# A change to a kernel

A Trainium2 kernel in raw Bass. Each change is traced through the code before it is run; then its result is given, and at the end why.

## The kernel

This version passes the check below. Parts that the changes do not touch are left out, as marked.

~~~python
from contextlib import ExitStack
import numpy as np
import concourse.bass as bass
from concourse import mybir
F32 = mybir.dt.float32
F16 = mybir.dt.float16
ALU = mybir.AluOpType
ACT = mybir.ActivationFunctionType
AX_X = mybir.AxisListType.X
P = 128
B, T, C = 32, 64, 256
J, CTX = 1601, 192
# ... lines 13 to 15 left out
NPAIR = B // 2
# ... lines 17 to 22 left out
DI, DS, DC = 512, 16, 4
KD = DI // P
# ... lines 25 to 27 left out
def bank(psum, i, n=512):
    return psum[:, 512 * i:512 * i + n]
class LayerNorm:
    def __init__(self, nc, ctx, tag, X, ident, psum, xT, nhalf):
        def sb(name, shape):
            return ctx.enter_context(nc.sbuf_tensor(f"{tag}_{name}", shape, F32))
        def sem(name):
            return ctx.enter_context(nc.semaphore(f"{tag}_{name}"))
        self.X, self.ident, self.psum, self.xT, self.nhalf = X, ident, psum, xT, nhalf
# ... lines 37 to 49 left out
    def vector(self, dve):
        st = self.stats
        with dve.Fori(0, NPAIR) as n:
            dve.bn_stats(st[:, bass.ds(n, 1), :].rearrange("p a s -> p (a s)"),
                         self.X[:, bass.ds(n, 1), :].rearrange("p a c -> p (a c)")).then_inc(self.stats_done, 1)
# ... lines 55 to 59 left out
        dve.scalar_tensor_tensor(self.rstd[:, :], self.diff[:, :], 0.25, self.diff[:, :], ALU.mult,
                                 ALU.mult).then_inc(self.stats_done, 1)
        dve.wait_ge(self.stats_done, NPAIR + 4)
        dve.tensor_scalar(self.mean[:, :], self.mean[:, :], 0.5, None, ALU.mult).then_inc(self.stats_done, 1)
# ... lines 64 to 72 left out
        dve.tensor_tensor(self.xn[:, :, :], self.xn[:, :, :],
                          self.rstd[:, :][:, :, None].to_broadcast([P, NPAIR, C]),
                          ALU.mult).then_inc(self.normed, 1)
    def gpsimd(self, pool):
        pool.wait_ge(self.var_done, 1)
        pool.tensor_tensor(self.rstd[:, :], self.var[:, :], self.nhalf[:, :], ALU.pow).then_inc(self.rstd_done, 1)
    def tensor(self, pe):
        pe.wait_ge(self.normed, 1)
        for g in range(NPAIR // 2):
            if g >= 2:
                pe.wait_ge(self.kept, g - 1)
            for n in range(2):
                for k in range(2):
                    ins = pe.transpose(bank(self.psum, g % 2)[:, (2 * n + k) * P:(2 * n + k + 1) * P],
                                       self.xn[:, 2 * g + n, k * P:(k + 1) * P], self.ident[:, :])
            ins.then_inc(self.turned, 1)
    def scalar(self, act):
        for g in range(NPAIR // 2):
            act.wait_ge(self.turned, g + 1)
            act.activation(self.xT[:, :, 2 * g * P:(2 * g + 2) * P].rearrange("p k (n t) -> p k n t", n=2),
                           bank(self.psum, g % 2).rearrange("p (n k t) -> p k n t", n=2, k=2),
                           ACT.Copy).then_inc(self.kept, 1)
def build(nc, a, out):
    with ExitStack() as top:
        def sem(name):
            return top.enter_context(nc.semaphore(name))
        def tensor_in(ctx):
            def sb(name, shape, dt=F32):
                return ctx.enter_context(nc.sbuf_tensor(name, shape, dt))
            return sb
        sb = tensor_in(top)
        psum = top.enter_context(nc.psum_tensor("psum", [P, 8 * 512], F32))
        X = sb("X", [P, NPAIR, C])
        ident = sb("ident", [P, P])
        nhalf = sb("nhalf", [P, NPAIR])
        xT = sb("xT", [P, 2, B * T + 2 * PAIR_TOK])
        attention(nc, a, sem, tensor_in, psum, X, ident, nhalf, xT)
        state_space(nc, a, sem, tensor_in, psum, X, ident, nhalf, xT)
        experts(nc, a, out, sem, tensor_in, psum, X, ident, nhalf, xT)
def attention(nc, a, sem, tensor_in, psum, X, ident, nhalf, xT):
    with ExitStack() as ctx:
        sb = tensor_in(ctx)
        Wq = sb("Wq", [P, 2, H * DK])
        WkS = sb("WkS", [P, HP, 2, 2 * P])
        Wvp = sb("Wvp", [P, 3 * HP, C])
        with ExitStack() as cs:
            sbs = tensor_in(cs)
            WvS = sbs("WvS", [P, HP, 3, P])
            Wpr = sbs("Wpr", [P, HP, C])
            bpr = sbs("bpr", [P, C])
# ... lines 123 to 125 left out
            ln = LayerNorm(nc, cs, "ln1", X, ident, psum, xT, nhalf)
            block = cs.enter_context(nc.Block())
            @block.sync
            def _(sp):
                sp.dma_start(X[:, :, :], a["x"].rearrange("(n p) c -> p n c", p=P)).then_inc(x_in, 16)
                sp.dma_start(ident[:, :], a["ident"]).then_inc(x_in, 16)
                sp.dma_start(bpr[:, :], a["bproj"].partition_broadcast(P)).then_inc(bias_in, 16)
                sp.dma_start(WvS[:, :, :, :], a["WvS"]).then_inc(w_in, 16)
                sp.dma_start(Wpr[:, :, :], a["Wproj"].rearrange("(g p) n -> p g n", p=P)).then_inc(w_in, 16)
                sp.dma_start(Wq[:, :, :], a["Wq"].rearrange("(k p) n -> p k n", p=P)).then_inc(w_in, 16)
                sp.dma_start(WkS[:, :, :, :], a["WkS"]).then_inc(w_in, 16)
                sp.wait_ge(w_in, 64)
            @block.vector
            def _(dve):
                dve.memset(nhalf[:, :], -0.5).then_inc(half_set, 1)
                dve.wait_ge(x_in, 32)
                ln.vector(dve)
                dve.wait_ge(bias_in, 16)
                dve.wait_ge(ln.normed, 1)
                dve.tensor_tensor(X[:, :, :], X[:, :, :], bpr[:, :][:, None, :].to_broadcast([P, NPAIR, C]), ALU.add)
            @block.gpsimd
            def _(pool):
                pool.wait_ge(half_set, 1)
                ln.gpsimd(pool)
                pool.wait_ge(ln.kept, 1)
                pool.tensor_copy(xT[:, :, B * T:B * T + PAIR_TOK], xT[:, :, 0:PAIR_TOK]).then_inc(wrap, 1)
            @block.tensor
            def _(pe):
                pe.wait_ge(x_in, 32)
                ln.tensor(pe)
                pe.wait_ge(w_in, 64)
                for g in range(HP):
                    for s in range(3):
                        n = 3 * g + s
                        if n >= 2:
                            pe.wait_ge(wvp_kept, n - 1)
                        pe.matmul(bank(psum, 2 + n % 2, C), WvS[:, g, s, :], Wpr[:, g, :],
                                  start=True, stop=True).then_inc(wvp_done, 1)
            @block.scalar
            def _(act):
                ln.scalar(act)
                for g in range(HP):
                    for s in range(3):
                        n = 3 * g + s
                        act.wait_ge(wvp_done, n + 1)
                        act.activation(Wvp[:, 2 * g + s if s < 2 else H + g, :], bank(psum, 2 + n % 2, C),
                                       ACT.Copy).then_inc(wvp_kept, 1)
# ... lines 173 to 216 left out
        GROUPS = [(0, 4), (4, 8), (8, 12), (12, 13)]
        block = ctx.enter_context(nc.Block())
# ... lines 219 to 221 left out
        def _(sp):
            with sp.Fori(0, NPAIR // 2) as i:
                for u in range(2):
                    for b in range(2):
# ... lines 226 to 230 left out
                        half = 7 * CTX
# ... lines 232 to 244 left out
        def _(pool):
            pool.sem_inc(stage_free[0], 1)
            pool.sem_inc(ctx_ready, CTX_AHEAD)
# ... lines 248 to 284 left out
        def _(pe):
# ... lines 286 to 310 left out
            with pe.Fori(0, NPAIR // 2) as i:
                for u in range(2):
# ... lines 313 to 315 left out
                    def score(t, chunks, u=u, at=at):
# ... lines 317 to 324 left out
                        for c in chunks:
                            lo, hi = 512 * c, min(J, 512 * (c + 1))
# ... lines 327 to 333 left out
                    def turn(t, g, at=at):
                        if g == 0:
                            pe.wait_ge(expd, at(16, t + 1))
                        pe.wait_ge(lo_kept, at(64, 4 * t + g - 1) + LO_AHEAD)
                        lo, hi = GROUPS[g]
                        for n in range(lo, hi):
                            w = P if n < JT else JR
                            ins = pe.transpose(psT[g % 2][0:w, (n - lo) * P:(n - lo + 1) * P],
                                               prob[:, n * P:n * P + w], ident[:, :])
                        ins.then_inc(turned, 1)
# ... lines 344 to 361 left out
                    def project(chunks, first=False, last=False):
                        for n, k in enumerate(chunks):
                            ins = pe.matmul(psP, OT[:, k, :], Wvp[:, k, :],
                                            start=(first and n == 0), stop=(last and n == len(chunks) - 1))
                        if last:
                            ins.then_inc(projected, 1)
# ... lines 368 to 403 left out
        def _(act):
            act.sem_inc(o_kept, AHEAD)
            def q_copy(half, v):
                act.wait_ge(q_done, v)
                act.activation(qT[:, 4 * half:4 * half + 4, :], psM.rearrange("p (g t) -> p g t", g=4),
                               ACT.Copy).then_inc(q_kept, 1)
# ... lines 410 to 420 left out
            with act.Fori(0, NPAIR // 2) as i:
                for u in range(2):
# ... lines 423 to 428 left out
                    def high(t, at=at):
                        for g, (lo, hi) in enumerate(GROUPS):
                            act.wait_ge(turned, at(64, 4 * t + g + 1))
                            w = P if g < 3 else JR
                            act.activation(pT[0][0:w, lo:hi, :],
                                           psT[g % 2][0:w, 0:(hi - lo) * P].rearrange("p (n h) -> p n h", h=P),
                                           ACT.Copy).then_inc(hi_kept, 1)
                    def sum_low(t, at=at):
                        act.wait_ge(summed, at(16, t + 1))
                        act.wait_ge(recip, at(16, t + 1))
                        act.activation(Olo[:, :], psO[:, CTX:2 * CTX], ACT.Copy,
                                       scale=rden[:, t % 2:t % 2 + 1]).then_inc(olo_kept, 1)
                    def o_copy(t, at=at):
# ... lines 442 to 449 left out
                        act.activation(OT[C1:P, H + tt, tok], psM[C1:P, P + T:2 * P], ACT.Copy).then_inc(o_kept, 1)
# ... lines 451 to 468 left out
        def _(dve):
            dve.sem_inc(normed, AHEAD)
            dve.sem_inc(x_added, 1)
            dve.sem_inc(lo_kept, LO_AHEAD)
            def qk_low(g, dst, v):
                dve.wait_ge(qk_hi, v)
                for c in range(2):
                    hi, lo = (dst[:, s, :, 2 * g * T:(2 * g + 2) * T].rearrange("p b (h t) -> p h b t", h=2)
# ... lines 477 to 482 left out
            with dve.Fori(0, NPAIR // 2) as i:
                for u in range(2):
# ... lines 485 to 487 left out
                    def maximum(t, at=at):
# ... lines 489 to 494 left out
                        dve.tensor_scalar(nb[:, t % 2:t % 2 + 1], mx[:, m:m + 1], mx[:, m + 1:m + 2], -SCALE,
                                          ALU.max, ALU.mult).then_inc(biased, 1)
                    def low(t, at=at):
                        for g, (lo, hi) in enumerate(GROUPS):
                            dve.wait_ge(hi_kept, at(64, 4 * t + g + 1))
                            w = P if g < 3 else JR
                            dve.tensor_tensor(pT[1][0:w, lo:hi, :],
                                              psT[g % 2][0:w, 0:(hi - lo) * P].rearrange("p (n h) -> p n h", h=P),
                                              pT[0][0:w, lo:hi, :], ALU.subtract).then_inc(lo_kept, 1)
                    def reciprocal(t, at=at):
                        dve.wait_ge(expd, at(16, t + 1))
                        dve.reciprocal(rden[:, t % 2:t % 2 + 1], den[:, t % 2:t % 2 + 1]).then_inc(recip, 1)
# ... lines 507 to 527 left out
                    xp = X[:, bass.ds(pair, 1), :].rearrange("p a c -> p (a c)")
                    dve.tensor_tensor(xp, psP, xp, ALU.add).then_inc(x_added, 1)
def norm_phase(nc, tag, sem, tensor_in, psum, X, ident, nhalf, xT):
    with ExitStack() as ctx:
        ln = LayerNorm(nc, ctx, tag, X, ident, psum, xT, nhalf)
        block = ctx.enter_context(nc.Block())
        @block.vector
        def _(dve):
            ln.vector(dve)
        @block.gpsimd
        def _(pool):
            ln.gpsimd(pool)
            pool.wait_ge(ln.kept, 1)
            pool.tensor_copy(xT[:, :, B * T:], xT[:, :, 0:2 * PAIR_TOK]).then_inc(ln.centred, 1)
        @block.tensor
        def _(pe):
            ln.tensor(pe)
        @block.scalar
        def _(act):
            ln.scalar(act)
def state_space(nc, a, sem, tensor_in, psum, X, ident, nhalf, xT):
    norm_phase(nc, "ln2", sem, tensor_in, psum, X, ident, nhalf, xT)
    GB = P // DS
    NG = B // GB
# ... lines 552 to 557 stand in the diff
        zs = sb("zs", [P, KD, B * T])
        Xtm = sb("Xtm", [P, NG * TB, DI], F16)
# ... lines 560 to 594 stand in the diff
            @block.sync
            def _(sp):
                sp.dma_start(Win[:, :, :], a["WinT"].rearrange("(k p) n -> p k n", p=P)).then_inc(ss_in, 16)
                with nc.allow_non_contiguous_dma(reason="small parameters"):
# ... lines 599 to 711 stand in the diff
        dec = sb("dec", [P, NG, T])
        Bb = sb("Bb", [P, NG, T])
        decb = sb("decb", [P, NG, 8])
        Bbb = sb("Bbb", [P, NG, 8])
        LC = sb("LC", [P, NG, 8 * 9 * GB])
        h1 = [sb(f"h1_{g}", [P, DI]) for g in range(NG)]
        h2 = [sb(f"h2_{g}", [P, DI]) for g in range(NG)]
        hs = [[sb(f"hs_{g}_{n}", [P, DI]) for n in range(2)] for g in range(NG)]
        BT = 8 * GB
        ysb = sb("ysb", [BT, NG, DI])
        yb = sb("yb", [P, NG, KD, 8, GB])
        psU = [bank(psum, n) for n in range(3)]
        psT = bank(psum, 3)
# ... lines 725 to 730 stand in the diff
        cleared = sem("cleared")
        lc_done = sem("lc_done")
        u_done = sem("ss_u_done")
        h1_done = sem("h1_done")
        h2_done = sem("h2_done")
        clipped = sem("clipped")
        y_done = sem("ss_y_done")
        ysb_kept = sem("ysb_kept")
        y_turned = sem("y_turned")
        yb_kept = sem("yb_kept")
        gated = sem("gated")
        y_ready = sem("y_ready")
        out_done = sem("ss_out_done")
        x2_added = sem("x2_added")
        block = ctx.enter_context(nc.Block())
        @block.sync
# ... lines 747 to 752 stand in the diff
            for g in range(NG):
                dve.memset(hs[g][1][:, :], 0.0).then_inc(clipped, 1)
            dve.memset(psum[0:BT, 4 * 512:8 * 512], 0.0).then_inc(cleared, 1)
            n = [0]
            def step(ins):
                ins.then_inc(dt_step, 1)
                n[0] += 1
            def last():
                dve.wait_ge(dt_step, n[0])
            step(dve.tensor_scalar(w[0][:, :], ABC[:, 2, :, :].rearrange("p g t -> p (g t)"), 0.0, None, ALU.min))
# ... lines 763 to 765 left out
            step(dve.reciprocal(w[3][:, :], w[2][:, :]))
            last()
            step(dve.tensor_tensor(w[4][:, :], w[1][:, :], w[3][:, :], ALU.mult))
            last()
            step(dve.tensor_tensor(w[5][:, :], w[4][:, :], w[4][:, :], ALU.mult))
            last()
            step(dve.tensor_scalar(w[2][:, :], w[5][:, :], 1.0 / 9, 1.0 / 7, ALU.mult, ALU.add))
            last()
            step(dve.tensor_tensor(w[3][:, :], w[2][:, :], w[5][:, :], ALU.mult))
            last()
            step(dve.scalar_tensor_tensor(w[2][:, :], w[3][:, :], 1.0 / 5, w[5][:, :], ALU.add, ALU.mult))
            last()
            step(dve.scalar_tensor_tensor(w[3][:, :], w[2][:, :], 1.0 / 3, w[5][:, :], ALU.add, ALU.mult))
            last()
            step(dve.scalar_tensor_tensor(w[2][:, :], w[3][:, :], 1.0, w[4][:, :], ALU.add, ALU.mult))
# ... lines 781 to 793 left out
            with dve.Fori(0, TB) as i:
# ... lines 795 to 800 left out
                def own_c(half, i=i):
                    lc = LC[:, :, :].rearrange("p g (t r) -> p g t r", r=9 * GB)[:, :, 4 * half:4 * half + 4, 0:GB]
                    dve.tensor_tensor(lc, ABC[:, 1, :, bass.ds(i * 8 + 4 * half, 4)][:, :, :, None].to_broadcast([P, NG, 4, GB]),
                                      m8[:, :][:, None, None, :].to_broadcast([P, NG, 4, GB]),
                                      ALU.mult).then_inc(lc_done, 1)
# ... lines 806 to 820 left out
            for p in range(NPAIR):
                dve.wait_ge(out_done, p + 1)
                dve.tensor_tensor(X[:, p, :], psW[p % 2], X[:, p, :], ALU.add).then_inc(x2_added, 1)
        @block.scalar
        def _(act):
            act.sem_inc(yb_kept, 1)
            act.wait_ge(dt_step, 1)
            act.activation(w[1][:, :], w[0][:, :], ACT.Exp).then_inc(dt_exp, 1)
# ... lines 829 to 833 left out
            def copy_sums(g, i):
                act.wait_ge(y_done, i * NS + (g + 5))
                act.wait_ge(y_turned, i * 2 + (g // 2 + 1))
                act.activation(ysb[:, g, :], psY[g], ACT.Copy).then_inc(ysb_kept, 1)
            def copy_turned(h, i):
                act.wait_ge(y_turned, i * 2 + (h + 3))
                act.wait_ge(gated, i * 4 + (2 * h + 2))
                act.activation(yb[:, 2 * h:2 * h + 2, :, :, :].rearrange("p g k t b -> p (g k t b)"), psT,
                               ACT.Copy).then_inc(yb_kept, 1)
            with act.Fori(0, TB) as i:
                def scalars(half, i=i):
                    act.activation(decb[:, :, 4 * half:4 * half + 4], dec[:, :, bass.ds(i * 8 + 4 * half, 4)], ACT.Copy)
                    act.activation(Bbb[:, :, 4 * half:4 * half + 4], Bb[:, :, bass.ds(i * 8 + 4 * half, 4)],
                                   ACT.Copy).then_inc(scal_a, 1)
                scalars(0)
                for k in range(NS):
# ... lines 850 to 853 left out
                    act.activation(h1[g][:, :], hs[g][(t + 1) % 2][:, :], ACT.Copy,
                                   scale=decb[:, g, t:t + 1]).then_inc(h1_done, 1)
# ... lines 856 to 866 left out
        def _(pool):
            pool.sem_inc(gated, 8)
            pool.memset(LC[:, :, :], 0.0).then_inc(cleared, 1)
            with pool.Fori(0, TB) as i:
                for g in range(NG):
                    def span(v, g=g, i=i):
                        return v[:, :, g * GT:(g + 1) * GT].rearrange("p k (b t) -> p k b t", b=GB)[:, :, :, bass.ds(i * 8, 8)]
                    z = span(zs)
                    pool.wait_ge(yb_kept, i * 2 + (g // 2 + 4))
                    pool.tensor_tensor(z, z, yb[:, g, :, :, :].rearrange("p k t b -> p k b t"), ALU.mult)\
                        .then_inc(gated, 1)
                for g in range(NG):
                    z, x = (v[:, :, g * GT:(g + 1) * GT].rearrange("p k (b t) -> p k b t", b=GB)[:, :, :, bass.ds(i * 8, 8)]
                            for v in (zs, xD))
                    pool.wait_ge(gated, i * 4 + (g + 9))
                    pool.tensor_tensor(z, z, x, ALU.add).then_inc(y_ready, 1)
        @block.tensor
        def _(pe):
            pe.sem_inc(y_done, 8)
            pe.sem_inc(y_turned, 2)
            pe.wait_ge(sel_in, 32)
            pe.wait_ge(cleared, 2)
            def turn_sums(h, i):
                pe.wait_ge(ysb_kept, i * 4 + (2 * h + 2))
                pe.wait_ge(yb_kept, i * 2 + (h + 1))
                pe.nop(nofuse=True)
                for g in range(2):
                    for n in range(KD):
                        ins = pe.transpose(psT[:, (g * KD + n) * BT:(g * KD + n + 1) * BT],
                                           ysb[:, 2 * h + g, n * P:(n + 1) * P], ident[0:BT, 0:BT])
                ins.then_inc(y_turned, 1)
            with pe.Fori(0, TB) as i:
                def sums(k, i=i):
                    t, g = divmod(k, NG)
# ... lines 901 to 907 left out
                for k in range(NS):
                    pe.wait_ge(h2_done, i * NS + ((3, 4, 4)[k] if k < 3 else k + 2))
                    t, g = divmod(k, NG)
                    pe.matmul(psU[k % 3], sel[:, t, :], Xtm[:, bass.ds(i + g * TB, 1), :].rearrange("p a c -> p (a c)"),
                              start=True, stop=True).then_inc(u_done, 1)
                    if k >= 4:
                        sums(k - 4)
                    if k in (6, 10):
                        turn_sums((k - 6) // 4, i)
                for k in range(NS - 4, NS):
                    sums(k)
# ... lines 919 to 924 stand in the diff
                for k in range(KD):
                    ins = pe.matmul(psW[p % 2], zs[:, k, p * PAIR_TOK:(p + 1) * PAIR_TOK], Wout[:, k, :],
                                    start=(k == 0), stop=(k == KD - 1))
                ins.then_inc(out_done, 1)
def experts(nc, a, out, sem, tensor_in, psum, X, ident, nhalf, xT):
    norm_phase(nc, "ln3", sem, tensor_in, psum, X, ident, nhalf, xT)
    with ExitStack() as ctx:
        sb = tensor_in(ctx)
        CH = 256
# ... lines 934 to 937 left out
        Whi = sb("Whi", [P, NPIECE, PW], F16)
        Wlo = sb("Wlo", [P, NPIECE, PW], F16)
# ... lines 940 to 957 left out
        with ExitStack() as cs:
            sbs = tensor_in(cs)
# ... lines 960 to 966 left out
            block = cs.enter_context(nc.Block())
            @block.sync
            def _(sp):
                sp.dma_start(gW1[:, :, :], a["gW1T"].rearrange("(k p) n -> p k n", p=P)).then_inc(w_small, 16)
                with nc.allow_non_contiguous_dma(reason="small parameters"):
                    sp.dma_start(gW2[:, :, :], a["gW2T"].rearrange("(k p) n -> p k n", p=P)).then_inc(w_small, 16)
                    sp.dma_start(gb1[:, :], a["gb1"].rearrange("(k p) -> p k", p=P)).then_inc(w_small, 16)
                    sp.dma_start(gb2c[:, :], a["gb2"].rearrange("(e o) -> e o", o=1)).then_inc(w_small, 16)
                sp.dma_start(gb2b[:, :], a["gb2"].partition_broadcast(P)).then_inc(w_small, 16)
                sp.dma_start(eb1[:, :], a["eb1"]).then_inc(w_small, 16)
                sp.dma_start(eb2[:, :], a["eb2"]).then_inc(w_small, 16)
                with sp.Fori(0, NPIECE // 2) as i:
                    for u in range(2):
                        sp.wait_ge(piece_lo, i * 2 + (u + 1))
                        sp.dma_start(stage[u][:, :], a["WF"][bass.ds(i * 2 + u, 1)].rearrange("a p n -> (a p) n"))\
                            .then_inc(piece_in[u], 16)
            @block.scalar
            def _(act):
                act.wait_ge(w_small, 112)
                for n in range(8):
                    m, c = divmod(n, 4)
                    act.wait_ge(gate_h, n + 1)
                    if n == 4:
                        act.wait_ge(g_step, 2)
                    act.activation(Hr[:, c, :], bank(psum, n % 2), ACT.Relu, bias=gb1[:, m:m + 1])\
                        .then_inc(gate_relu, 1)
                with act.Fori(0, NPIECE // 2) as i:
                    for u in range(2):
                        act.wait_ge(piece_in[u], i * 16 + 16)
                        act.nop(nofuse=True)
                        act.activation(Whi[:, bass.ds(i * 2 + u, 1), :].rearrange("p a n -> p (a n)"), stage[u][:, :],
                                       ACT.Copy).then_inc(piece_hi, 1)
            @block.vector
            def _(dve):
                dve.sem_inc(piece_lo, 2)
# ... lines 1002 to 1009 left out
                dve.tensor_scalar(hsd[:, :, :, :].rearrange("p m d t -> p m d t"),
                                  hs[:, :, :][:, :, None, :].to_broadcast([P, 2, 2, T]), 1.0 / B, None,
                                  ALU.mult).then_inc(g_step, 1)
# ... lines 1013 to 1016 left out
                dve.tensor_tensor(Gt[:, :], bank(psum, 3, E), gb2b[:, :], ALU.add).then_inc(g_kept, 1)
# ... lines 1018 to 1021 left out
                dve.tensor_copy(B1[:, :, :], bank(psum, 5).rearrange("p (f t) -> p f t", f=FT)).then_inc(g_kept, 1)
# ... lines 1023 to 1031 left out
            def _(pe):
# ... lines 1033 to 1060 left out
                pe.matmul(bank(psum, 6, C), G8[:, :], eb2[:, :], start=True, stop=True).then_inc(g_mm, 1)
# ... lines 1062 to 1069 left out
        x_hi = sem("x_hi")
        x_lo = sem("x_lo")
# ... lines 1072 to 1078 left out
        block = ctx.enter_context(nc.Block())
        UA = 8
        @block.tensor
        def _(pe):
            with pe.Fori(0, NCH) as i:
                for f in range(FT):
                    if f == 0:
                        pe.wait_ge(x_lo, i * 2 + 2)
# ... lines 1087 to 1110 left out
        def _(act):
            def split(v):
                for k in range(2):
                    act.wait_ge(x_gated, v(k + 1))
                    act.activation(Xhi[:, k, :, :], Xg[:, :, :], ACT.Copy).then_inc(x_hi, 1)
            split(lambda n: n)
            with act.Fori(0, NCH) as i:
                for f in range(FT):
                    act.wait_ge(h_pre, i * 8 + (f + 1) + 2)
                    act.activation(Hhi[:, f, :], pre[f % 2][:, :], ACT.Relu).then_inc(h_hi, 1)
                split(lambda n: i * 2 + (n + 2))
        @block.vector
        def _(dve):
            def gate_input(step, v):
                for k in range(2):
# ... lines 1126 to 1135 left out
                    dve.wait_ge(x_hi, v(k + 1))
                    dve.tensor_tensor(Xlo[:, k, :, :], Xg[:, :, :], Xhi[:, k, :, :], ALU.subtract).then_inc(x_lo, 1)
                    dve.wait_ge(x_lo, v(k + 1))
            dve.sem_inc(h_pre, 2)
            dve.sem_inc(mixed, UA)
            gate_input(0, lambda n: n)
            with dve.Fori(0, NCH) as i:
                for f in range(FT):
                    dve.wait_ge(h_done, i * 8 + (f + 1))
                    dve.tensor_tensor(pre[f % 2][:, :].rearrange("p (b t) -> p b t", t=T),
                                      bank(psum, f % 2, CH).rearrange("p (b t) -> p b t", t=T),
# ... lines 1147 to 1152 left out
                for tt in range(2):
                    for e in range(E):
                        if e % 2 == 0:
                            dve.wait_ge(u_done, i * 8 + (4 * tt + e // 2 + 1))
                        ps = bank(psum, 2 + e // 2)[:, (e % 2) * C:(e % 2 + 1) * C]
                        src = (X[:, bass.ds(i * 2 + tt, 1), :].rearrange("p a c -> p (a c)") if e == 0
                               else acc[(e - 1) % 2][:, tt, :])
                        if e == 0:
                            dve.wait_ge(stored, i * 16 + 16)
                        else:
                            dve.wait_ge(mixed, i * 16 + (8 * tt + e) + UA)
                        dve.scalar_tensor_tensor(acc[e % 2][:, tt, :], ps, Gt[:, e:e + 1], src, ALU.mult,
                                                 ALU.add).then_inc(mixed, 1)
        @block.sync
        def _(sp):
            sp.sem_inc(stored, 16)
            with sp.Fori(0, NCH) as i:
                sp.wait_ge(mixed, i * 16 + 16 + UA)
                sp.dma_start(out[bass.ds(i * CH, CH), :].rearrange("(n p) c -> p n c", p=P),
                             acc[(E - 1) % 2][:, :, :]).then_inc(stored, 16)
            sp.wait_ge(stored, 16 * (NCH + 1))
def kernel(**inputs):
    import concourse.bacc as bacc
    from concourse.bass_utils import run_bass_kernel_spmd
    given = {k.removeprefix("L0_"): np.asarray(v) for k, v in inputs.items()}
    Wkv, ctx = given["xattn_Wkv"], given["ctx_768"]
    HD = H * DK
    wk, wv = (w.T.reshape(HP, 2, DK, CTX) for w in (Wkv[:, :HD], Wkv[:, HD:]))
    WkS = np.zeros((2, DK, HP, 2, 2 * P), np.float32)
    WvS = np.zeros((2, DK, HP, 3, P), np.float32)
    for h2 in range(2):
        k, v = wk[:, h2].transpose(1, 0, 2), wv[:, h2].transpose(1, 0, 2)
        WkS[h2, :, :, h2, :CTX] = k
        WkS[h2, :, :, h2, CTX:] = k[:, :, P:]
# ... lines 1187 to 1196 stand in the diff
    w1 = given["ffn_eW1"].reshape(E, DFF, 2, P).transpose(0, 3, 2, 1)
    w2 = given["ffn_eW2"].reshape(E, C, FT, P).transpose(2, 3, 0, 1)
    arrays = {
        "x": given["x"].reshape(B * T, C),
        "ident": np.eye(P, dtype=np.float32),
        "ctxT": ctx.transpose(0, 2, 1),
        "ctxN": ctx[:, :JT * P].reshape(B, JT, P, CTX).transpose(0, 2, 1, 3),
        "ctxR": ctx[:, JT * P:],
# ... lines 1205 to 1211 stand in the diff
        "gW1T": given["ffn_gW1"].T, "gb1": given["ffn_gb1"], "gW2T": given["ffn_gW2"].T, "gb2": given["ffn_gb2"],
        "eb1": given["ffn_eb1"], "eb2": given["ffn_eb2"],
        "WF": np.concatenate([w1.reshape(E, P, 2 * DFF), w2.reshape(FT, P, E * C)]),
    }
    arrays = {f"in_{k}": np.ascontiguousarray(v) for k, v in arrays.items()}
    nc = bacc.Bacc("TRN2", target_bir_lowering=False, num_devices=1)
    a = {k.removeprefix("in_"): nc.dram_tensor(k, v.shape, mybir.dt.from_np(v.dtype), kind="ExternalInput").ap() for k, v in arrays.items()}
    out = nc.dram_tensor("out_0", (B * T, C), F32, kind="ExternalOutput").ap()
    build(nc, a, out)
    r = run_bass_kernel_spmd(nc, [arrays], core_ids=[0])
    return r.results[0]["out_0"].reshape(B, T, C)
~~~

## The check

Each version is built for the chip and then run in the instruction-level simulator with its race detector on. The run must end, and the outputs must be finite and agree with the reference within bounds. A version can fail by a data race, a semaphore race, a deadlock, NaN or inf, wrong values, a read of memory that it has not written, or a refusal by the build. The simulator fills memory that was never written with NaN and refuses most reads of bytes that still belong to an earlier tile.

## Change 1, to the kernel above

~~~diff
--- before.py
+++ after.py
@@ -552,6 +552,7 @@
     GT = GB * T
     TB = T // 8
     WIN = (2 * GB - 1) * DS
+    XR = 4 * DS
     with ExitStack() as ctx:
         sb = tensor_in(ctx)
         xD = sb("xD", [P, KD, B * T])
@@ -560,35 +561,34 @@
         ABC = sb("ABC", [P, 3, NG, T])
         Dp = sb("Dp", [P, KD])
         eA = sb("eA", [P, 1])
-        Wout = sb("Wout", [P, KD, C])
         ss_in = sem("ss_in")
         ea_ready = sem("ea_ready")
-        abc_kept = sem("abc_kept")
         with ExitStack() as cs:
             sbs = tensor_in(cs)
             Win = sbs("Win", [P, 2, 2 * DI])
-            WxW = sbs("WxW", [P, KD, 3, WIN])
+            Wx = sbs("Wx", [P, KD, XR])
+            spread = sbs("spread", [XR, 3, WIN])
+            xd = sbs("xd", [XR, NG, GB, T])
             cw = sbs("cw", [P, KD, DC])
             cb = sbs("cb", [P, KD])
             ident16 = sbs("ident16", [P, P], F16)
             xpad = sbs("xpad", [P, KD, GB, DC - 1 + T])
             xc = sbs("xc", [P, KD, GT])
-            sg = sbs("sg", [P, KD, GT])
-            xs = xc
+            xs = [sbs(f"xs{n}", [P, KD, GT]) for n in range(2)]
             x16 = sbs("x16", [P, KD, TB, 2, 8 * GB], F16)
             in_done = sem("in_done")
             x_copied = sem("x_copied")
             taps = sem("taps")
-            sig_exp = sem("sig_exp")
-            sig_one = sem("sig_one")
-            sig_rec = sem("sig_rec")
+            z_sig = sem("z_sig")
+            x_sig = sem("x_sig")
             xs_done = sem("xs_done")
             zs_done = sem("zs_done")
-            xd_kept = sem("xd_kept")
             x_hi = sem("x16_hi")
             x_lo = sem("x16_lo")
             x_turned = sem("x_turned")
             xtm_kept = sem("xtm_kept")
+            xd_done = sem("xd_done")
+            xd_kept = sem("xd_kept")
             abc_done = sem("abc_done")
             pad_set = sem("pad_set")
             block = cs.enter_context(nc.Block())
@@ -599,113 +599,137 @@
                     sp.dma_start(cw[:, :, :], a["convw"].rearrange("(k p) n -> p k n", p=P)).then_inc(ss_in, 16)
                     sp.dma_start(cb[:, :], a["convb"].rearrange("(k p) -> p k", p=P)).then_inc(ss_in, 16)
                     sp.dma_start(Dp[:, :], a["Dp"].rearrange("(k p) -> p k", p=P)).then_inc(ss_in, 16)
-                sp.dma_start(WxW[:, :, :, :], a["WxW"].rearrange("(k p) q n -> p k q n", p=P)).then_inc(ss_in, 16)
+                sp.dma_start(Wx[:, :, :], a["Wx"].rearrange("(k p) n -> p k n", p=P)).then_inc(ss_in, 16)
+                sp.dma_start(spread[:, :, :], a["spread"]).then_inc(ss_in, 16)
                 sp.dma_start(eA[:, :], a["A_log8"]).then_inc(ss_in, 16)
                 sp.dma_start(ident16[:, :], a["ident16"]).then_inc(ss_in, 16)
-                sp.dma_start(Wout[:, :, :], a["WoutT"].rearrange("(k p) n -> p k n", p=P)).then_inc(ss_in, 16)
             @block.tensor
             def _(pe):
+                def project(g, m):
+                    if m == 0 and g:
+                        pe.wait_ge(x_copied, g)
+                    if m == 0 and g >= 2:
+                        pe.wait_ge(xtm_kept, 4 * (g - 1))
+                    if m == 1 and g:
+                        pe.wait_ge(zs_done, g)
+                    for k in (2, 3, 0, 1):
+                        if m == 0 and g >= 2 and k == 0:
+                            pe.wait_ge(xd_kept, g - 1)
+                        for half in range(2):
+                            ins = pe.matmul(bank(psum, 4 * m + k),
+                                            Win[:, half, (4 * m + k) * P:(4 * m + k + 1) * P],
+                                            xT[:, half, g * GT:(g + 1) * GT], start=(half == 0), stop=(half == 1))
+                    ins.then_inc(in_done, 1)
+                def turn(g, q):
+                    half = bank(psum, 1 + q % 3).bitcast(F16)
+                    if q == 0:
+                        pe.wait_ge(x_lo, g + 1)
+                    if q == 3:
+                        pe.wait_ge(xtm_kept, 4 * g + 1)
+                    for n in range(2):
+                        for k in range(KD):
+                            ins = pe.transpose(half[:, (4 * n + k) * P:(4 * n + k + 1) * P],
+                                               x16[:, k, 2 * q + n, :, :].rearrange("p h n -> p (h n)"), ident16[:, :])
+                    ins.then_inc(x_turned, 1)
+                def dbl(g):
+                    if g:
+                        pe.wait_ge(xd_kept, g)
+                    for k in range(KD):
+                        ins = pe.matmul(psum[0:XR, 0:GT], Wx[:, k, :], xs[g % 2][:, k, :], start=(k == 0),
+                                        stop=(k == KD - 1))
+                    ins.then_inc(xd_done, 1)
                 pe.wait_ge(ss_in, 128)
-                with pe.Fori(0, NG) as g:
-                    pe.wait_ge(abc_kept, g + 1)
-                    for m in range(2):
-                        if m == 1:
-                            pe.wait_ge(xtm_kept, g * 4 + 4)
-                        for k in range(KD):
-                            for half in range(2):
-                                ins = pe.matmul(bank(psum, 4 * m + k),
-                                                Win[:, half, (4 * m + k) * P:(4 * m + k + 1) * P],
-                                                xT[:, half, bass.ds(g * GT, GT)], start=(half == 0), stop=(half == 1))
-                        ins.then_inc(in_done, 1)
-                    pe.wait_ge(x_lo, g + 1)
-                    pe.wait_ge(zs_done, g + 1)
-                    for q in range(4):
-                        half = bank(psum, 4 + q).bitcast(F16)
-                        for n in range(2):
-                            for k in range(KD):
-                                ins = pe.transpose(half[:, (4 * n + k) * P:(4 * n + k + 1) * P],
-                                                   x16[:, k, 2 * q + n, :, :].rearrange("p h n -> p (h n)"),
-                                                   ident16[:, :])
-                        ins.then_inc(x_turned, 1)
-                    for q in range(3):
-                        for b in range(GB):
-                            lo = (GB - 1 - b) * DS
-                            for k in range(KD):
-                                ins = pe.matmul(psum[:, q * T:(q + 1) * T], WxW[:, k, q, lo:lo + P],
-                                                xs[:, k, b * T:(b + 1) * T], start=(b == 0 and k == 0),
-                                                stop=(b == GB - 1 and k == KD - 1))
-                    ins.then_inc(abc_done, 1)
+                for g in range(NG + 1):
+                    if g < NG:
+                        project(g, 0)
+                        project(g, 1)
+                    if g:
+                        pe.wait_ge(x_copied, min(g + 1, NG))
+                        for q in range(3):
+                            turn(g - 1, q)
+                        dbl(g - 1)
+                        turn(g - 1, 3)
+                pe.wait_ge(xd_kept, NG)
+                pe.wait_ge(zs_done, NG)
+                for q in range(3):
+                    for b in range(GB):
+                        lo = (GB - 1 - b) * DS
+                        ins = pe.matmul(psum[:, 2048 + q * NG * T:2048 + (q + 1) * NG * T], spread[:, q, lo:lo + P],
+                                        xd[:, :, b, :], start=(b == 0), stop=(b == GB - 1))
+                ins.then_inc(abc_done, 1)
             @block.scalar
             def _(act):
-                act.sem_inc(abc_kept, 1)
                 act.wait_ge(ss_in, 128)
                 act.activation(eA[:, :], eA[:, :], ACT.Exp).then_inc(ea_ready, 1)
                 act.wait_ge(pad_set, 1)
-                with act.Fori(0, NG) as g:
-                    act.wait_ge(in_done, g * 2 + 1)
-                    act.activation(xpad[:, :, :, DC - 1:], psum[:, 0:2048].rearrange("p (k b t) -> p k b t", k=KD, b=GB),
-                                   ACT.Copy).then_inc(x_copied, 1)
-                    act.wait_ge(taps, g * 16 + 16)
-                    act.activation(sg[:, :, :], xc[:, :, :], ACT.Exp, scale=-1.0).then_inc(sig_exp, 1)
-                    act.wait_ge(sig_exp, g * 2 + 1)
-                    act.activation(sg[:, :, :], sg[:, :, :], ACT.Copy, bias=1.0).then_inc(sig_one, 1)
-                    act.wait_ge(xs_done, g + 1)
-                    for k in range(KD):
-                        ins = act.activation(x16[:, k, :, 0, :].rearrange("p c (t b) -> p b c t", b=GB),
-                                             xs[:, k, :].rearrange("p (b c t) -> p b c t", b=GB, c=TB), ACT.Copy)
-                    ins.then_inc(x_hi, 1)
-                    act.wait_ge(in_done, g * 2 + 2)
-                    act.activation(sg[:, :, :], psum[:, 2048:].rearrange("p (k n) -> p k n", k=KD), ACT.Exp,
-                                   scale=-1.0).then_inc(sig_exp, 1)
-                    act.wait_ge(sig_exp, g * 2 + 2)
-                    act.activation(sg[:, :, :], sg[:, :, :], ACT.Copy, bias=1.0).then_inc(sig_one, 1)
-                    act.nop(nofuse=True)
-                    for k in range(KD):
-                        act.activation(xD[:, k, bass.ds(g * GT, GT)], xs[:, k, :], ACT.Copy, scale=Dp[:, k:k + 1])
-                    act.wait_ge(abc_done, g + 1)
-                    act.nop(nofuse=True)
-                    act.activation(ABC[:, :, bass.ds(g, 1), :].rearrange("p q a t -> p q (a t)"),
-                                   psum[:, 0:3 * T].rearrange("p (q t) -> p q t", q=3), ACT.Copy).then_inc(abc_kept, 1)
+                for g in range(NG + 1):
+                    if g < NG:
+                        act.wait_ge(in_done, 2 * g + 1)
+                        if g:
+                            act.wait_ge(taps, 16 * g)
+                        act.activation(xpad[:, :, :, DC - 1:],
+                                       psum[:, 0:2048].rearrange("p (k b t) -> p k b t", k=KD, b=GB),
+                                       ACT.Copy).then_inc(x_copied, 1)
+                        act.wait_ge(in_done, 2 * g + 2)
+                        act.activation(zs[:, :, g * GT:(g + 1) * GT], psum[:, 2048:].rearrange("p (k n) -> p k n", k=KD),
+                                       ACT.Sigmoid).then_inc(z_sig, 1)
+                    if g:
+                        for q in range(4):
+                            act.wait_ge(x_turned, 4 * (g - 1) + q + 1)
+                            act.activation(Xtm[:, (g - 1) * TB + 2 * q:(g - 1) * TB + 2 * q + 2, :].rearrange("p a c -> p (a c)"),
+                                           bank(psum, 1 + q % 3).bitcast(F16), ACT.Copy).then_inc(xtm_kept, 1)
+                    if g < NG:
+                        act.wait_ge(taps, 16 * g + 16)
+                        if g >= 2:
+                            act.wait_ge(xd_done, g - 1)
+                            act.wait_ge(x_lo, g - 1)
+                        act.activation(xs[g % 2][:, :, :], xc[:, :, :], ACT.Sigmoid).then_inc(x_sig, 1)
+                        act.wait_ge(xs_done, g + 1)
+                        for k in range(KD):
+                            ins = act.activation(x16[:, k, :, 0, :].rearrange("p c (t b) -> p b c t", b=GB),
+                                                 xs[g % 2][:, k, :].rearrange("p (b c t) -> p b c t", b=GB, c=TB), ACT.Copy)
+                        ins.then_inc(x_hi, 1)
+                        for k in range(KD):
+                            act.activation(xD[:, k, g * GT:(g + 1) * GT], xs[g % 2][:, k, :], ACT.Copy, scale=Dp[:, k:k + 1])
+                    if g:
+                        act.wait_ge(xd_done, g)
+                        act.activation(xd[:, g - 1, :, :].rearrange("p b t -> p (b t)"), psum[0:XR, 0:GT],
+                                       ACT.Copy).then_inc(xd_kept, 1)
+                act.wait_ge(abc_done, 1)
+                act.activation(ABC[:, :, :, :].rearrange("p q g t -> p (q g t)"), psum[:, 2048:2048 + 3 * NG * T],
+                               ACT.Copy)
             @block.gpsimd
             def _(pool):
                 pool.memset(xpad[:, :, :, 0:DC - 1], 0.0).then_inc(pad_set, 1)
-                with pool.Fori(0, NG) as g:
+                for g in range(NG):
                     pool.wait_ge(x_hi, g + 1)
                     for k in range(KD):
                         v = x16[:, k, :, :, :].rearrange("p c h (t b) -> p h b c t", b=GB)
-                        ins = pool.tensor_tensor(v[:, 1], xs[:, k, :].rearrange("p (b c t) -> p b c t", b=GB, c=TB),
+                        ins = pool.tensor_tensor(v[:, 1], xs[g % 2][:, k, :].rearrange("p (b c t) -> p b c t", b=GB, c=TB),
                                                  v[:, 0], ALU.subtract)
                     ins.then_inc(x_lo, 1)
             @block.vector
             def _(dve):
-                dve.sem_inc(xtm_kept, 4)
                 dve.wait_ge(ss_in, 128)
-                with dve.Fori(0, NG) as g:
+                for g in range(NG):
                     dve.wait_ge(x_copied, g + 1)
-                    dve.wait_ge(abc_kept, g + 1)
                     for k in range(KD):
                         dve.tensor_scalar(xc[:, k, :].rearrange("p (b t) -> p b t", b=GB), xpad[:, k, :, DC - 1:],
                                           cw[:, k, DC - 1:DC], cb[:, k:k + 1], ALU.mult, ALU.add).then_inc(taps, 1)
                     for j in range(DC - 1):
                         for k in range(KD):
-                            dve.wait_ge(taps, g * 16 + (4 * j + k + 1))
+                            dve.wait_ge(taps, 16 * g + 4 * j + k + 1)
                             v = xc[:, k, :].rearrange("p (b t) -> p b t", b=GB)
                             dve.scalar_tensor_tensor(v, xpad[:, k, :, j:j + T], cw[:, k, j:j + 1], v, ALU.mult,
                                                      ALU.add).then_inc(taps, 1)
-                    dve.wait_ge(sig_one, g * 2 + 1)
-                    dve.reciprocal(sg[:, :, :], sg[:, :, :]).then_inc(sig_rec, 1)
-                    dve.wait_ge(sig_rec, g * 2 + 1)
-                    dve.tensor_tensor(xs[:, :, :], xc[:, :, :], sg[:, :, :], ALU.mult).then_inc(xs_done, 1)
-                    dve.wait_ge(sig_one, g * 2 + 2)
-                    dve.reciprocal(sg[:, :, :], sg[:, :, :]).then_inc(sig_rec, 1)
-                    dve.wait_ge(sig_rec, g * 2 + 2)
-                    dve.tensor_tensor(zs[:, :, bass.ds(g * GT, GT)], psum[:, 2048:].rearrange("p (k n) -> p k n", k=KD),
-                                      sg[:, :, :], ALU.mult).then_inc(zs_done, 1)
-                    for q in range(4):
-                        dve.wait_ge(x_turned, g * 4 + (q + 1))
-                        dve.tensor_copy(Xtm[:, bass.ds(g * TB + 2 * q, 2), :].rearrange("p a c -> p (a c)"),
-                                        bank(psum, 4 + q).bitcast(F16)).then_inc(xtm_kept, 1)
+                    dve.wait_ge(z_sig, g + 1)
+                    z = zs[:, :, g * GT:(g + 1) * GT]
+                    dve.tensor_tensor(z, psum[:, 2048:].rearrange("p (k n) -> p k n", k=KD), z, ALU.mult)\
+                       .then_inc(zs_done, 1)
+                    dve.wait_ge(x_sig, g + 1)
+                    dve.tensor_tensor(xs[g % 2][:, :, :], xc[:, :, :], xs[g % 2][:, :, :], ALU.mult).then_inc(xs_done, 1)
         NS = 8 * NG
+        Wout = sb("Wout", [P, KD, C])
         sel = sb("sel", [P, 8, P], F16)
         m8 = sb("m8", [P, GB])
         w = [sb(f"dtw{n}", [P, NG * T]) for n in range(6)]
@@ -725,6 +749,7 @@
         psY = [psum[0:BT, (4 + g) * 512:(5 + g) * 512] for g in range(NG)]
         psW = [bank(psum, 6, C), bank(psum, 7, C)]
         sel_in = sem("sel_in")
+        wout_in = sem("wout_in")
         dt_step = sem("dt_step")
         dt_exp = sem("dt_exp")
         scal_a = sem("scal_a")
@@ -747,6 +772,7 @@
         def _(sp):
             sp.dma_start(sel[:, :, :], a["sel"]).then_inc(sel_in, 16)
             sp.dma_start(m8[:, :], a["m8"]).then_inc(sel_in, 16)
+            sp.dma_start(Wout[:, :, :], a["WoutT"].rearrange("(k p) n -> p k n", p=P)).then_inc(wout_in, 16)
         @block.vector
         def _(dve):
             dve.sem_inc(h2_done, 4)
@@ -919,6 +945,7 @@
             for h in range(2):
                 turn_sums(h, TB)
             pe.wait_ge(y_ready, 4 * TB)
+            pe.wait_ge(wout_in, 16)
             for p in range(NPAIR):
                 if p >= 2:
                     pe.wait_ge(x2_added, p - 1)
@@ -1187,10 +1214,10 @@
         WvS[h2, :, :, h2] = v[:, :, :P]
         WvS[h2, :, :, 2, h2 * C1:(h2 + 1) * C1] = v[:, :, P:]
     WxT, side = given["attn_W_xproj"].T, P - DS
-    WxW = np.zeros((DI, 3, P + side), np.float32)
-    WxW[:, 0, side:P] = WxT[:, :DS]
-    WxW[:, 1, side:P] = WxT[:, DS:2 * DS]
-    WxW[:, 2, side:P] = WxT[:, 2 * DS:]
+    Wx = np.concatenate([WxT[:, :2 * DS], np.repeat(WxT[:, 2 * DS:], 2 * DS, axis=1)], axis=1)
+    spread = np.zeros((4 * DS, 3, P + side), np.float32)
+    for q in range(3):
+        spread[q * DS:(q + 1) * DS, q, side:P] = np.eye(DS, dtype=np.float32)
     eye = np.eye(8, dtype=np.float16)
     sel = np.broadcast_to(eye[:, None, :, None, None] * eye[None, :, None, :, None], (2, 8, 8, 8, 8, DS))
     sel = sel.reshape(P, 8, P)
@@ -1205,7 +1232,7 @@
         "Wq": given["xattn_Wq"], "WkS": WkS.reshape(P, HP, 2, 2 * P), "WvS": WvS.reshape(P, HP, 3, P),
         "Wproj": given["xattn_Wproj"], "bproj": given["xattn_bproj"],
         "WinT": given["attn_W_in"].T, "convw": given["attn_conv_w"], "convb": given["attn_conv_b"],
-        "WxW": WxW, "A_log8": np.tile(given["attn_A_log"], P // DS).reshape(P, 1), "Dp": given["attn_D_param"],
+        "Wx": Wx, "spread": spread, "A_log8": np.tile(given["attn_A_log"], P // DS).reshape(P, 1), "Dp": given["attn_D_param"],
         "sel": sel, "m8": np.repeat(np.eye(P // DS, dtype=np.float32), DS, axis=0),
         "ident16": np.eye(P, dtype=np.float16),
         "WoutT": given["attn_W_out"].T,
~~~

### Trace

1. The hunks, in order.
 - `XR = 4 * DS` = 64.
 - Buffers: `Wout` is no longer allocated before `cs`. `WxW`, `sg` and the alias `xs = xc` go. `Wx`, `spread`, `xd` and two `xs` tiles come. `sig_*` and `abc_kept` go, and `z_sig`, `x_sig`, `xd_done` come.
 - Sync: the DMAs for `WxW` and `Wout` are replaced by `Wx` and `spread`.
 - PE: unrolled and skewed. `project` uses banks 0-3 and 4-7, `turn` banks 1-3, `dbl` bank 0, and the final spread banks 4 and 5.
 - ACT: unrolled, uses `ACT.Sigmoid`, copies `Xtm` and `xd`, and makes one `ABC` copy.
 - Pool and DVE: unrolled, with `xs[g % 2]`.
 - `Wout` is allocated after `cs`, with `wout_in`.
 - Host: `Wx` and `spread` arrays.

2. Shapes: GB = 8, NG = 4, GT = 512, TB = 8, WIN = 240. The old host line put `WxT[:, 2 * DS:]` into 16 columns. With one column, the repeat gives 32, so `Wx` has 32 + 32 = 64 = XR columns. Sixteen columns would break the DMA shape. The stated array `A_log8` and the single projected scalar per token in `ABC[:, 2]` fit one column, but the input's shape itself is not printed. `spread` is (64, 3, 240), equal to its tile.

3. Does the two-stage product give the old `ABC`? `dbl` gives row r, column (b, t). In the spread, `lo = (7 - b) * 16` and the identity sits at columns 112..127, so output partitions are 16b..16b+15, taken from rows 16q..16q+15. Rows 32..47 all hold the scalar. The rhs `xd[:, :, b, :]` runs over (g, t), 256 columns, and the copy reads `(q g t)` at 2048 + 256q + 64g + t. These match. Rows 48..63 of `spread` are zero, and the matching `xd` rows are finite products. Groups q = 0 and q = 1 share bank 4. The second group's start clears the written-bits only after q = 0 has ended, and the Trainium skill (PSUM) says bits, not data, are cleared. Each output stays in one bank: 2048..2559, then 2560..2815.

4. Space in the inner scope. Outer: X 16384, ident 512, nhalf 64, xT 18432 (a 128-token pair), xD, zs and Xtm 32768 each, ABC 3072, Dp and eA 20. That is 136788. Inner: Win 8192, Wx 1024, spread 2880, xd 8192, small ones 336, xpad 8576, xc 8192, xs 16384, x16 8192. That is 61968. The total 198756 is below about 208 KiB. After `cs` the set is what it was. Semaphores: four gone, four new.

5. DMA count: Win, cw, cb, Dp, Wx, spread, eA, ident16 are eight, so 128, as waited. `Wout` is written in the second block and read after `pe.wait_ge(wout_in, 16)`.

6. Banks 0-3, first trips. PE g=0 projects both halves, `in_done` 2. ACT copies bank 0-3 (`x_copied` 1). PE g=1 writes them after `x_copied` 1, then waits `x_copied` 2 before `turn(0, 0)` in bank 1. `dbl(0)` overwrites bank 0, also after 2. `turn(0, 3)` returns to bank 1 after `xtm_kept` 1. At g=2, `xtm_kept` 4 covers banks 1-3 and `xd_kept` 1 precedes k=0. The order (2, 3, 0, 1) puts that wait before bank 0. These close.

7. Last trip, PE g=4: no `project` runs, so no wait on `xtm_kept` 12 comes before `turn(3, 0)` writes bank 1, last filled by `turn(2, 3)`. Is the copy out ordered? `turn(3, 0)` waits `x_lo` 4, Pool raised that after `x_hi` 4, and ACT raised `x_hi` 4 in its trip g=3 after the four `Xtm` copies of group 2. The Trainium skill (TensorE) calls ACT strict FIFO, and the PSUM page attaches updates to completion, so the later increment follows the copies. Banks 2 and 3 ride on the same chain. `dbl(3)` waits `xd_kept` 3. `turn(3, 3)` waits `xtm_kept` 13, which ACT raises in its trip 4.

8. Banks 4-7: ACT reads for the sigmoid, then `z_sig`, then DVE reads, then `zs_done`. `project(g, 1)` waits `zs_done` g, and the spread waits 4. No two engines meet there. ACT's final read follows `abc_done` 1.

9. `xs` reuse: ACT at g=2 overwrites `xs[0]` after `xd_done` 1 (`dbl(0)`) and `x_lo` 1 (Pool, group 0). ACT's own x16 and xD reads come earlier in its queue: `x_lo` 1 covers the x16 reads through `x_hi` 1, and `x_turned` 1, which PE raises after waiting `x_copied` 2, covers both. DVE's in-place product waits `x_sig`. At g=3, counts 2 and 2 cover group 1. `dbl(g)` reads after `x_lo` g+1, waited by `turn(g, 0)`, hence after `xs_done`.

10. `x16` is single. Does ACT at g=1 overwrite it before the transposes of group 0? ACT waits `x_turned` 4 in the same trip, before `x_hi`. Those transposes had waited `x_lo` 1, so Pool's reads are over as well.

11. `xc` and `xpad`: ACT overwrites `xpad` after `taps` 16g. DVE overwrites `xc` at g after `x_copied` g+1, which ACT issues after `xs_done` g and after its own sigmoid of g-1. Taps go 4 + 12 = 16 a trip, with waits 16g+1..16g+12 in order.

12. Deadlock. ACT g=1: `in_done` 3 needs `x_copied` 1; `in_done` 4 needs `zs_done` 1, which DVE gives before it needs anything of trip 1. `x_turned` 1..3 need `x_copied` 2 and `x_lo` 1, both given. The fourth needs `xtm_kept` 1, given by ACT's first copy. `xd_done` 1 is already raised. PE g=2 needs `xd_kept` 1, at the end of ACT trip 1. ACT g=4: `x_turned` 13..16, `xd_done` 4, then `xd_kept` 4 frees the spread. No cycle.

13. `abc_kept` is gone, and the last `ABC` copy carries no increment. The printed next-block read of `ABC` never waited on it. In `attention` the first block's add to X also ends its block bare, and the second block reads behind the same boundary, so likely the block's end orders it. Whether a left-out line still names `abc_kept` cannot be seen.

14. Legality: PE operands on 64 partitions starting at 0, outputs in PSUM. DVE's `zs` product has one PSUM input. Pool touches SBUF only. ACT reads F16 from PSUM into SBUF, which the PSUM page allows for any dtype. The one new form is a two-dimensional free moving operand `xd[:, :, b, :]` against a flat 256-column output; the element counts agree, and the Trainium skill does not say more. `Sigmoid` is a listed function, so silu as x times sigmoid is the same value.

15. Weighing: no fault is certain or possible on the printed lines. The riskiest access is `turn(3, 0)` into bank 1 without its own `xtm_kept` wait, closed by `pe.wait_ge(x_lo, g + 1)` through `x_hi` on ACT. Left over are builder doubts: the operand's rank and the unseen name. The forecast is a pass.

Verdict before the run: it passes the check (chance of passing: 87 in 100).

### Result

The version passed the check.

## Why change 1 passed

A near version failed with a data race:

~~~text
PsumBankConflict: PSUM bank conflict (core 0): Activation READ(psum) and the earlier PE WRITE(psum) both use PSUM bank 2, partitions 0-31, and nothing orders them: the earlier instruction is PE instruction #50 and engine Activation is only synchronized with PE instructions through #40.
Prior Instruction I-219 :  PE Matmult out=[dt.float32@psum_set+1024:[[4096, 128], [1, 512]]] in=[dt.float32@xT_set+2816:[[4608, 128], [1, 512]], dt.float32@Win_set+1280:[[2048, 128], [1, 128]]] start_tensor_calc=False stop_tensor_calc=True tile_size=(128, 128) tile_position=(0, 0) 
[cut]
~~~

From that version to this one (the hunks that bear on the fault; 13 others are left out):

~~~diff
--- before.py
+++ after.py
@@ -602,9 +607,13 @@
             def _(pe):
                 def project(g, m):
+                    if m == 0 and g:
+                        pe.wait_ge(x_copied, g)
+                    if m == 0 and g >= 2:
+                        pe.wait_ge(xtm_kept, 4 * (g - 1))
                     if m == 1 and g:
                         pe.wait_ge(zs_done, g)
                     for k in (2, 3, 0, 1):
                         if m == 0 and g >= 2 and k == 0:
-                            pe.wait_ge(abc_kept, g - 1)
+                            pe.wait_ge(xd_kept, g - 1)
                         for half in range(2):
                             ins = pe.matmul(bank(psum, 4 * m + k),
~~~

`project(g, 0)` refills banks 0 to 3 once per group, with `turn` and `dbl` using them in between, while ACT copies all four at once from `psum[:, 0:2048]`. The easiest break is PE running on into the next group's `project(g, 0)` before that copy has read the last one. The line that prevents it is `if m == 0 and g: pe.wait_ge(x_copied, g)`.

The near version's `project` lacks it. There `project(1, 0)` has no wait in front of `k` = 2, its first value, since `zs_done` guards only `m == 1` and the waits on `abc_kept` start at `g >= 2`. In the passing version the other wait on `x_copied` comes only later, before `turn`; the near version's loop is not printed.

The message fits exactly:
- `xT_set+2816` is 2304 + 512, so half 1 of group 1.
- `Win_set+1280` is 1024 + 256, so half 1, `k` = 2.
- The output at 1024 is bank 2.

Counting 32 LayerNorm transposes, 8 matmuls of `project(0, 0)` and 8 of `project(0, 1)`, this is #50. ACT is synchronized through #40, the end of `project(0, 0)`, which is `in_done` 1. The unordered read is therefore the `xpad` copy of group 0.

The deciding rule is in the Trainium skill (PSUM) and in the message: two engines on one bank and quadrant must be ordered.

On a chip. No chip run of this version is shown, and a pass in the simulator leaves that open.

The trace in hindsight. The forecast was right. Step 6 decided it: "PE g=1 writes them after `x_copied` 1" names the wait that the near version lacked. The recount agrees: 136788 + 61968 = 198756 bytes, eight DMAs for 128, taps 4 + 12 = 16 a trip, and `xtm_kept` 13 for the last turn.

The result settles the doubts of steps 13 to 15: no left-out line breaks on the removed `abc_kept`, and the build takes `xd[:, :, b, :]` as moving operand. Step 14 rested on no stated rule there. Step 13 inferred order at the block's end from `attention`; the race detector raised nothing there.

Step 15 ranked `turn(3, 0)` as riskiest. The near run broke instead at `project(1, 0)`, which step 6 had closed.

To carry over. When a PE loop is unrolled and skewed so that the next group's matmuls come before the previous group's later work, check that each refill of a PSUM bank waits for the copy-out of the last fill, starting with the second trip's first matmul.
